# Setup one-hot build for the six small tables: separate PSUM sources for the Vector and Scalar engines, with the matching TensorE order and semaphores

A Trainium2 kernel in raw Bass, reviewed for correctness before it was run.

## The reference

~~~python
import numpy as np
import jax
import jax.numpy as jnp
def _softmax(x, axis=-1):
    return jax.nn.softmax(x, axis=axis)
def _gelu(x):
    return jax.nn.gelu(x, approximate=True)
def _silu(x):
    return jax.nn.silu(x)
def _sigmoid(x):
    return jax.nn.sigmoid(x)
def _layernorm(x, axis=-1, eps=1e-05):
    m = jnp.mean(x, axis=axis, keepdims=True)
    v = jnp.var(x, axis=axis, keepdims=True)
    return (x - m) / jnp.sqrt(v + eps)
def _scatter_add(tgt, idx, src, axis=0):
    return tgt.at[idx].add(src)
def _segment_sum(src, seg, n):
    return jax.ops.segment_sum(src, seg, n)
kernel_name = 'mk_dlrm_tower_d1_rec_r8_6d1f04'
def setup_inputs(seed: int=0):
    np.random.seed(seed)
    _w = jnp.asarray
    def _rec_inputs():
        import jax
        import jax.numpy as jnp
        _tk = jax.random.key(seed)
        ids = jnp.stack([jax.random.randint(jax.random.fold_in(_tk, 200 + f), (2048,), 0, v, jnp.int32) for f, v in enumerate([1250, 125000, 1000, 1250, 12500, 1000, 1000, 12500, 12500, 1250, 1000, 1250, 12500, 1000, 1000, 12500, 1250, 12500, 1250, 12500, 1000, 1250, 1000, 1000, 1000, 1250])], axis=1)
        tbl_0 = 0.05 * jax.random.normal(jax.random.fold_in(_tk, 500 + 0), (1250, 128), jnp.float32)
        tbl_1 = 0.05 * jax.random.normal(jax.random.fold_in(_tk, 500 + 1), (125000, 128), jnp.float32)
        tbl_2 = 0.05 * jax.random.normal(jax.random.fold_in(_tk, 500 + 2), (1000, 128), jnp.float32)
        tbl_3 = 0.05 * jax.random.normal(jax.random.fold_in(_tk, 500 + 3), (1250, 128), jnp.float32)
        tbl_4 = 0.05 * jax.random.normal(jax.random.fold_in(_tk, 500 + 4), (12500, 128), jnp.float32)
        tbl_5 = 0.05 * jax.random.normal(jax.random.fold_in(_tk, 500 + 5), (1000, 128), jnp.float32)
        tbl_6 = 0.05 * jax.random.normal(jax.random.fold_in(_tk, 500 + 6), (1000, 128), jnp.float32)
        tbl_7 = 0.05 * jax.random.normal(jax.random.fold_in(_tk, 500 + 7), (12500, 128), jnp.float32)
        tbl_8 = 0.05 * jax.random.normal(jax.random.fold_in(_tk, 500 + 8), (12500, 128), jnp.float32)
        tbl_9 = 0.05 * jax.random.normal(jax.random.fold_in(_tk, 500 + 9), (1250, 128), jnp.float32)
        tbl_10 = 0.05 * jax.random.normal(jax.random.fold_in(_tk, 500 + 10), (1000, 128), jnp.float32)
        tbl_11 = 0.05 * jax.random.normal(jax.random.fold_in(_tk, 500 + 11), (1250, 128), jnp.float32)
        tbl_12 = 0.05 * jax.random.normal(jax.random.fold_in(_tk, 500 + 12), (12500, 128), jnp.float32)
        tbl_13 = 0.05 * jax.random.normal(jax.random.fold_in(_tk, 500 + 13), (1000, 128), jnp.float32)
        tbl_14 = 0.05 * jax.random.normal(jax.random.fold_in(_tk, 500 + 14), (1000, 128), jnp.float32)
        tbl_15 = 0.05 * jax.random.normal(jax.random.fold_in(_tk, 500 + 15), (12500, 128), jnp.float32)
        tbl_16 = 0.05 * jax.random.normal(jax.random.fold_in(_tk, 500 + 16), (1250, 128), jnp.float32)
        tbl_17 = 0.05 * jax.random.normal(jax.random.fold_in(_tk, 500 + 17), (12500, 128), jnp.float32)
        tbl_18 = 0.05 * jax.random.normal(jax.random.fold_in(_tk, 500 + 18), (1250, 128), jnp.float32)
        tbl_19 = 0.05 * jax.random.normal(jax.random.fold_in(_tk, 500 + 19), (12500, 128), jnp.float32)
        tbl_20 = 0.05 * jax.random.normal(jax.random.fold_in(_tk, 500 + 20), (1000, 128), jnp.float32)
        tbl_21 = 0.05 * jax.random.normal(jax.random.fold_in(_tk, 500 + 21), (1250, 128), jnp.float32)
        tbl_22 = 0.05 * jax.random.normal(jax.random.fold_in(_tk, 500 + 22), (1000, 128), jnp.float32)
        tbl_23 = 0.05 * jax.random.normal(jax.random.fold_in(_tk, 500 + 23), (1000, 128), jnp.float32)
        tbl_24 = 0.05 * jax.random.normal(jax.random.fold_in(_tk, 500 + 24), (1000, 128), jnp.float32)
        tbl_25 = 0.05 * jax.random.normal(jax.random.fold_in(_tk, 500 + 25), (1250, 128), jnp.float32)
        _rk = jax.random.fold_in(_tk, 7)
        r_dense_features = -0.000520686 + 1.00062 * jax.random.normal(jax.random.fold_in(_rk, 101), (2048, 128), jnp.float32)
        W_top1 = 0.0405887 * jax.random.normal(jax.random.fold_in(_tk, 801), (607, 512), jnp.float32)
        W_top2 = 0.0441942 * jax.random.normal(jax.random.fold_in(_tk, 802), (512, 256), jnp.float32)
        W_top3 = 0.0625 * jax.random.normal(jax.random.fold_in(_tk, 803), (256, 1), jnp.float32)
        b_top1 = jnp.zeros((512,), jnp.float32)
        b_top2 = jnp.zeros((256,), jnp.float32)
        return (r_dense_features, ids, tbl_0, tbl_1, tbl_2, tbl_3, tbl_4, tbl_5, tbl_6, tbl_7, tbl_8, tbl_9, tbl_10, tbl_11, tbl_12, tbl_13, tbl_14, tbl_15, tbl_16, tbl_17, tbl_18, tbl_19, tbl_20, tbl_21, tbl_22, tbl_23, tbl_24, tbl_25, W_top1, b_top1, W_top2, b_top2, W_top3)
    r_dense_features, ids, tbl_0, tbl_1, tbl_2, tbl_3, tbl_4, tbl_5, tbl_6, tbl_7, tbl_8, tbl_9, tbl_10, tbl_11, tbl_12, tbl_13, tbl_14, tbl_15, tbl_16, tbl_17, tbl_18, tbl_19, tbl_20, tbl_21, tbl_22, tbl_23, tbl_24, tbl_25, W_top1, b_top1, W_top2, b_top2, W_top3 = _rec_inputs()
    def _L0_rec_setup():
        import jax, jax.numpy as jnp
        import numpy as np
        F = 26
        B, D = (2048, 128)
        _IU0, _IU1 = np.triu_indices(F + 1, k=1)
        _IU0 = jnp.asarray(_IU0)
        _IU1 = jnp.asarray(_IU1)
        key = jax.random.key(seed)
        k1, k2 = jax.random.split(key)
        dense_features = jax.random.normal(k1, (B, D), dtype=jnp.float32)
        sparse_features = jax.random.normal(k2, (B, F, D), dtype=jnp.float32)
        return {'dense_features': dense_features, 'sparse_features': sparse_features}
    _L0_rec_all = _L0_rec_setup()
    _L0_rec_in = {k: v for k, v in _L0_rec_all.items() if k in ()}
    del _L0_rec_all
    return {'r_dense_features': r_dense_features, 'ids': ids, 'tbl_0': tbl_0, 'tbl_1': tbl_1, 'tbl_2': tbl_2, 'tbl_3': tbl_3, 'tbl_4': tbl_4, 'tbl_5': tbl_5, 'tbl_6': tbl_6, 'tbl_7': tbl_7, 'tbl_8': tbl_8, 'tbl_9': tbl_9, 'tbl_10': tbl_10, 'tbl_11': tbl_11, 'tbl_12': tbl_12, 'tbl_13': tbl_13, 'tbl_14': tbl_14, 'tbl_15': tbl_15, 'tbl_16': tbl_16, 'tbl_17': tbl_17, 'tbl_18': tbl_18, 'tbl_19': tbl_19, 'tbl_20': tbl_20, 'tbl_21': tbl_21, 'tbl_22': tbl_22, 'tbl_23': tbl_23, 'tbl_24': tbl_24, 'tbl_25': tbl_25, 'W_top1': W_top1, 'b_top1': b_top1, 'W_top2': W_top2, 'b_top2': b_top2, 'W_top3': W_top3}
def reference(r_dense_features, ids, tbl_0, tbl_1, tbl_2, tbl_3, tbl_4, tbl_5, tbl_6, tbl_7, tbl_8, tbl_9, tbl_10, tbl_11, tbl_12, tbl_13, tbl_14, tbl_15, tbl_16, tbl_17, tbl_18, tbl_19, tbl_20, tbl_21, tbl_22, tbl_23, tbl_24, tbl_25, W_top1, b_top1, W_top2, b_top2, W_top3):
    import jax
    import jax.numpy as jnp
    def _L0_rec_ref(dense_features, sparse_features):
        import jax, jax.numpy as jnp
        import numpy as np
        F = 26
        B, D = (2048, 128)
        _IU0, _IU1 = np.triu_indices(F + 1, k=1)
        _IU0 = jnp.asarray(_IU0)
        _IU1 = jnp.asarray(_IU1)
        combined = jnp.concatenate([dense_features[:, None, :], sparse_features], axis=1)
        interactions = jnp.einsum('bfd,bgd->bfg', combined, combined)
        interactions_flat = interactions[:, _IU0, _IU1]
        return jnp.concatenate([dense_features, interactions_flat], axis=1)
    e = jnp.stack([tbl_0[ids[:, 0]], tbl_1[ids[:, 1]], tbl_2[ids[:, 2]], tbl_3[ids[:, 3]], tbl_4[ids[:, 4]], tbl_5[ids[:, 5]], tbl_6[ids[:, 6]], tbl_7[ids[:, 7]], tbl_8[ids[:, 8]], tbl_9[ids[:, 9]], tbl_10[ids[:, 10]], tbl_11[ids[:, 11]], tbl_12[ids[:, 12]], tbl_13[ids[:, 13]], tbl_14[ids[:, 14]], tbl_15[ids[:, 15]], tbl_16[ids[:, 16]], tbl_17[ids[:, 17]], tbl_18[ids[:, 18]], tbl_19[ids[:, 19]], tbl_20[ids[:, 20]], tbl_21[ids[:, 21]], tbl_22[ids[:, 22]], tbl_23[ids[:, 23]], tbl_24[ids[:, 24]], tbl_25[ids[:, 25]]], axis=1)
    z = _L0_rec_ref(r_dense_features, e)
    z = z.reshape(z.shape[0], -1)
    h = jnp.concatenate([z, r_dense_features], axis=1)
    h = jnp.maximum(h @ W_top1 + b_top1, 0.0)
    h = jnp.maximum(h @ W_top2 + b_top2, 0.0)
    y = h @ W_top3
    return y
_drawn_inputs = setup_inputs
def setup_inputs(seed=0):
    import zlib
    import numpy as np
    out = dict(_drawn_inputs(seed))
    spreads = {'b_top1': (0.0, 0.1), 'b_top2': (0.0, 0.1)}
    factors = {}
    for name, (base, spread) in spreads.items():
        noise = np.random.default_rng([zlib.crc32(name.encode()), seed]).standard_normal(out[name].shape)
        drawn = base * np.exp(spread * noise) if base else spread * noise
        out[name] = jnp.asarray(drawn.astype(out[name].dtype))
    for name, factor in factors.items():
        out[name] = (out[name] * factor).astype(out[name].dtype)
    return out
~~~

## The kernel before

This version failed with a data race:

~~~text
PsumBankConflict: PSUM bank conflict (core 0): DVE READ(ids_ps) and the earlier Activation READ(ids_ps) both use PSUM bank 6, partitions 0-31, and nothing orders them: the earlier instruction is Activation instruction #7 and engine DVE is only synchronized with Activation instructions through #0. Two engines may not access one 2048-byte PSUM bank within the same 32-partition quadrant at the same time, reads included and whether or not their bytes overlap (here partitions 0-124 on Activation and 0-124 on DVE): the bank is one single-ported RAM per partition and the hardware does not arbitrate. On trn2 the NEFF runs to completion and NRT reports TRAINIUM_NC_ERROR_TYPE_PSUM_COLLISION (NRT_EXEC_COMPLETED_WITH_ERR, code 1004), a colliding read can return corrupted data and a colliding Activation or DVE write is mostly dropped; measured for every pairing of a PE write, an Activation read or write and a DVE read or write in one block, clean across quadrants and across banks. Order the two with a semaphore wait, or put them on different banks. (neuron-cc's scheduler fences such pairs, in a pass concourse does not run; Tile serializes the accesses to each PSUM bank.)
Prior Instruction I-2647 : ACT Activation out=[dt.float32@h2_set:[[512, 125], [1, 512]]] in=[dt.float32@ids_ps_set:[[512, 125], [1, 512]], dt.float32@minus_row_set+5:[[8, 125], [1, 1]], 1, 0] func=ActivationFunctionType.Square  update:S[apart_ready]++1
[cut]
~~~

~~~python
from contextlib import ExitStack
import concourse.bass as bass
from concourse import mybir
ALU = mybir.AluOpType
ACT = mybir.ActivationFunctionType
F32 = mybir.dt.float32
BF16 = mybir.dt.bfloat16
F32R = mybir.dt.float32r
I32 = mybir.dt.int32
U32 = mybir.dt.uint32
P = 128
BATCH = 2048
DIM = 128
TABLES = 26
FEATS = TABLES + 1
FEATS_PAD = 32
LEFT = FEATS - 1
PAIRS = FEATS * (FEATS - 1) // 2
H1, H2 = 512, 256
TILES = BATCH // P
DUOS = TILES // 2
COLS = 2 * P
LANES = 4
QT = P // LANES
QD = 2 * QT
QB = 4
DOT_BANKS = QT // QB
STAT = (LANES - 1) * FEATS_PAD + LEFT
PICK_SETS = [(5, 6), (13, 14), (23, 24)]
PICKED = [f for s in PICK_SETS for f in s]
SETS = len(PICK_SETS)
PICKS = len(PICKED)
PICK_ROWS = 1000
PICK_CHUNKS = 8
PICK_K = PICK_ROWS // PICK_CHUNKS
PARTS = 2
HIGH_BITS = -(1 << 12)
GATHERED = [f for f in range(TABLES) if f not in PICKED]
SLOTS = [0] + [f + 1 for f in GATHERED]
ROW_BUFS = 4
TB = 4
FEAT_BATCHES = -(-len(SLOTS) // TB)
TURN_BATCHES = -(-(LEFT // 2) // TB)
PCHUNKS = 3
PK = PAIRS // PCHUNKS
L1_STEP = TURN_BATCHES + PCHUNKS
L2_STEP = L1_STEP + H1 // P
L3_STEP = L2_STEP + H2 // P
TAIL_STEPS = L3_STEP + 1
PICK_PIECES = 4
DVE_CHUNKS = 4
BUILD_PIECES = 4
assert PK * PCHUNKS == PAIRS and PICK_K * PICK_CHUNKS == PICK_ROWS
assert FEAT_BATCHES % 2 == 0 and TAIL_STEPS % 2 == 0 and LEFT % 2 == 0
def runs(features):
    found = []
    for at, f in enumerate(features):
        if found and f == found[-1][1] + found[-1][2]:
            found[-1][2] += 1
        else:
            found.append([at, f, 1])
    return found
def pair_base(b):
    return b * (FEATS - 1) - b * (b - 1) // 2
def build(nc, dense, ids, tables, W1, b1, W2, b2, W3, out):
    with ExitStack() as ctx:
        def sb(name, shape, dt=F32):
            return ctx.enter_context(nc.sbuf_tensor(name, shape, dt))
        def ps(name, shape):
            return ctx.enter_context(nc.psum_tensor(name, shape, F32))
        def sem(name):
            return ctx.enter_context(nc.semaphore(name))
        idx = sb("idx", [P, ROW_BUFS, TABLES], I32)
        rows = sb("rows", [P, ROW_BUFS, len(SLOTS), DIM])
        feats = sb("feats", [P, 2, P, FEATS_PAD])
        dots = sb("dots", [P, LEFT, QD])
        pairs = sb("pairs", [QD, LANES, PAIRS])
        pairs_t = sb("pairs_t", [PK, PCHUNKS, COLS])
        dense_t = sb("dense_t", [P, 2, LANES, 2, QT])
        h1 = sb("h1", [P, H1 // P, COLS])
        h2 = sb("h2", [P, H2 // P, COLS])
        narrow = sb("narrow", [P, BATCH])
        y = narrow[FEATS_PAD:FEATS_PAD + 1, :]
        ids_t = narrow[0:2 * PICKS, 0:BATCH // 2].bitcast(BF16)
        spread = narrow[0:2 * PICKS, BATCH // 2:BATCH // 2 + PICKS * P // 2].bitcast(BF16).rearrange("k (t p) -> k t p", t=PICKS)
        ident = sb("ident", [P, P])
        w1_dense = sb("w1_dense", [P, H1])
        w1_dense2 = h1[:, 0:2, :].rearrange("p c s -> p (c s)")
        w1_pairs = sb("w1_pairs", [PK, PCHUNKS, H1])
        w2 = sb("w2", [P, H1 // P, H2])
        w3 = sb("w3", [P, H2 // P])
        bias1 = sb("bias1", [P, H1 // P])
        bias2 = sb("bias2", [P, H2 // P])
        parts = sb("parts", [PICK_K, PICKS, PARTS, PICK_CHUNKS, DIM], F32R)
        onehot = sb("onehot", [PICK_K, 2, PICK_CHUNKS, 2 * COLS], F32R)
        scratch = [feats[0:PICK_K, n // 4, n % 4 * QT:(n % 4 + 1) * QT, :].rearrange("k (c s) f -> k c (s f)", c=PICK_CHUNKS)
                   for n in range(8)]
        stage, high = scratch[0:PICKS], scratch[PICKS:PICKS + 2]
        apart = [h1[0:PICK_K, 2:4, :].rearrange("k c s -> k (c s)"), h2[0:PICK_K, 0:2, :].rearrange("k c s -> k (c s)")]
        spare = dots[:, :, :].rearrange("p b q -> p (b q)")
        ids_all = spare[:, 0:TILES * TABLES].bitcast(I32).rearrange("p (t f) -> p t f", t=TILES)
        spare = spare[:, TILES * TABLES:]
        ids_hl = spare[:, 0:TILES * 2 * PICKS].rearrange("p (t f) -> p t f", t=TILES)
        ids_hi = spare[:, TILES * 2 * PICKS:TILES * 3 * PICKS].bitcast(BF16)[:, 0:TILES * PICKS].rearrange("p (t f) -> p t f", t=TILES)
        row_int = sb("row_int", [P, PICK_CHUNKS], I32)
        row_of = sb("row_of", [P, PICK_CHUNKS])
        minus_row = sb("minus_row", [P, PICK_CHUNKS])
        feat_ps = [ps(f"feat_ps{k}", [P, TB, P]) for k in range(2)]
        dot_ps = [ps(f"dot_ps{k}", [P, QB, P]) for k in range(2)]
        tail_ps = [ps(f"tail_ps{k}", [P, TB, P]) for k in range(2)]
        ids_ps = ps("ids_ps", [P, 2 * COLS])
        pick_ps = ps("pick_ps", [P, 2, COLS])
        idx_in = [sem(f"idx_in{i}") for i in range(ROW_BUFS)]
        dense_in = [sem(f"dense_in{i}") for i in range(ROW_BUFS)]
        rows_in = [sem(f"rows_in{i}") for i in range(ROW_BUFS)]
        sp_passed = sem("sp_passed")
        pool_passed = sem("pool_passed")
        pe_passed = sem("pe_passed")
        w1_in = sem("w1_in")
        w1p_in = sem("w1p_in")
        w2_in = sem("w2_in")
        small_in = sem("small_in")
        ids_in = sem("ids_in")
        table_in = [sem(f"table_in{n}") for n in range(PICKS)]
        ident_zero = sem("ident_zero")
        ident_ready = sem("ident_ready")
        spread_zero = sem("spread_zero")
        spread_half = sem("spread_half")
        spread_ready = sem("spread_ready")
        row_int_ready = sem("row_int_ready")
        row_of_ready = sem("row_of_ready")
        minus_row_ready = sem("minus_row_ready")
        apart_ready = sem("apart_ready")
        act_onehot_ready = sem("act_onehot_ready")
        feats_zero = sem("feats_zero")
        w1_summed = sem("w1_summed")
        ids_hi_ready = sem("ids_hi_ready")
        ids_hl_ready = sem("ids_hl_ready")
        ids_turned = sem("ids_turned")
        ids_t_ready = sem("ids_t_ready")
        high_ready = sem("high_ready")
        high_cut = sem("high_cut")
        low_cut = sem("low_cut")
        feat_done = sem("feat_done")
        dot_done = sem("dot_done")
        tail_done = sem("tail_done")
        spread_done = sem("spread_done")
        pick_done = sem("pick_done")
        feat_out = [sem("feat_out_dve"), sem("feat_out_act")]
        dot_out = sem("dot_out")
        tail_out = [sem("tail_out_act"), sem("tail_out_dve")]
        onehot_ready = sem("onehot_ready")
        pick_out = sem("pick_out")
        y_out = sem("y_out")
        y_v = y.rearrange("o (u i q j) -> o u j i q", u=DUOS, i=2, j=LANES)
        ids_v = ids.rearrange("(g i p) f -> p g i f", p=P, i=ROW_BUFS)
        dense_v = dense.rearrange("(g i p) d -> p g i d", p=P, i=ROW_BUFS)
        block = ctx.enter_context(nc.Block())
        @block.sync
        def _(sp):
            def load_tile(g, i):
                sp.dma_start(idx[:, i, :], ids_v[:, g, i, :] if isinstance(g, int) else
                             ids_v[:, bass.ds(g, 1), i, :].rearrange("p g f -> p (g f)")).then_inc(idx_in[i], 16)
                sp.dma_start(rows[:, i, 0, :], dense_v[:, g, i, :] if isinstance(g, int) else
                             dense_v[:, bass.ds(g, 1), i, :].rearrange("p g d -> p (g d)")).then_inc(dense_in[i], 16)
            def load_table(n):
                sp.dma_start(stage[n], tables[PICKED[n]].rearrange("(k c) d -> k c d", c=PICK_CHUNKS)).then_inc(table_in[n], 16)
            load_tile(0, 0)
            sp.dma_start(ids_all, ids.rearrange("(t p) f -> p t f", p=P)).then_inc(ids_in, 16)
            for n in range(PICKS):
                load_table(n)
                if n + 1 < ROW_BUFS:
                    load_tile(0, n + 1)
            sp.dma_start(w1_pairs[:, :, :], W1[DIM:DIM + PAIRS, :].rearrange("(c k) n -> k c n", c=PCHUNKS)).then_inc(w1p_in, 16)
            sp.dma_start(w2[:, :, :], W2.rearrange("(c k) n -> k c n", k=P)).then_inc(w2_in, 16)
            with sp.Fori(1, TILES // ROW_BUFS) as g:
                for i in range(ROW_BUFS):
                    sp.wait_ge(feat_done, g * (ROW_BUFS * FEAT_BATCHES) + (i + 1 - ROW_BUFS) * FEAT_BATCHES)
                    sp.sem_inc(sp_passed, 1)
                    load_tile(g, i)
            sp.wait_ge(tail_out[1], DUOS * (TAIL_STEPS // 2) + 1)
            sp.dma_start(out.rearrange("(o s) one -> o (s one)", o=1), y).then_inc(y_out, 16)
            sp.wait_ge(y_out, 16)
        @block.gpsimd
        def _(pool):
            def gather_tile(i):
                for slot, f in enumerate(GATHERED):
                    pool.indirect_dma_start(
                        out=rows[:, i, 1 + slot, :], out_offset=None, in_=tables[f][:, :],
                        in_offset=bass.IndirectOffsetOnAxis(ap=idx[:, i, f:f + 1].bitcast(U32), axis=0),
                    ).then_inc(rows_in[i], 16)
            nc.gpsimd.memset(ident[:, :], 0.0).then_inc(ident_zero, 1)
            nc.gpsimd.memset(spread, 0.0).then_inc(spread_zero, 1)
            nc.gpsimd.iota(row_int[:, :], pattern=[[1, PICK_CHUNKS]], base=0, channel_multiplier=PICK_CHUNKS
                           ).then_inc(row_int_ready, 1)
            pool.wait_ge(ident_zero, 1)
            nc.gpsimd.affine_select(out=ident[:, :], in_=ident[:, :], compare_op=ALU.not_equal, fill=1.0,
                                    base=0, pattern=[[-1, P]], channel_multiplier=1).then_inc(ident_ready, 1)
            for part, before, after in ((0, spread_zero, spread_half), (1, spread_half, spread_ready)):
                pool.wait_ge(before, 1)
                nc.gpsimd.affine_select(out=spread, in_=spread, compare_op=ALU.not_equal, fill=1.0,
                                        base=-part * PICKS, pattern=[[-1, PICKS], [0, P]], channel_multiplier=1
                                        ).then_inc(after, 1)
            for i in range(ROW_BUFS):
                pool.wait_ge(idx_in[i], 16)
                gather_tile(i)
            with pool.Fori(1, TILES // ROW_BUFS) as g:
                for i in range(ROW_BUFS):
                    pool.wait_ge(idx_in[i], (g + 1) * 16)
                    pool.wait_ge(feat_done, g * (ROW_BUFS * FEAT_BATCHES) + (i + 1 - ROW_BUFS) * FEAT_BATCHES)
                    pool.sem_inc(pool_passed, 1)
                    gather_tile(i)
        @block.tensor
        def _(pe):
            def feat_batch(g, buf, b):
                if b == 0:
                    pe.wait_ge(dense_in[buf], (g + 1) * 16)
                    pe.wait_ge(rows_in[buf], (g + 1) * (16 * len(GATHERED)))
                n = buf * FEAT_BATCHES + b
                pe.wait_ge(feat_out[b % 2], g * (ROW_BUFS * FEAT_BATCHES // 2) + n // 2 + 1)
                for s in range(b * TB, min(b * TB + TB, len(SLOTS))):
                    mm = pe.transpose(feat_ps[b % 2][:, s % TB, :], rows[:, buf, s, :], ident[:, :])
                mm.then_inc(feat_done, 1)
            def dot_tile(g, duo, i, next_tile):
                buf = 2 * duo + i
                pe.wait_ge(feat_out[0], g * (ROW_BUFS * FEAT_BATCHES // 2) + (buf + 1) * (FEAT_BATCHES // 2) + 1)
                pe.wait_ge(feat_out[1], g * (ROW_BUFS * FEAT_BATCHES // 2) + (buf + 1) * (FEAT_BATCHES // 2) + 1)
                pe.wait_ge(pick_out, g * (2 * SETS) + (duo + 1) * SETS + 1)
                for k in range(DOT_BANKS):
                    pe.wait_ge(dot_out, g * (ROW_BUFS * DOT_BANKS) + buf * DOT_BANKS + k + 1)
                    for n in range(QB):
                        x = feats[:, i, (k * QB + n) * LANES:(k * QB + n + 1) * LANES, :]
                        mm = pe.matmul(dot_ps[k % 2][0:STAT, n, 0:LANES * LEFT], x.rearrange("d s f -> d (s f)")[:, 1:1 + STAT],
                                       x[:, :, 0:LEFT], start=True, stop=True)
                    mm.then_inc(dot_done, 1)
                    if next_tile and k < FEAT_BATCHES:
                        feat_batch(*next_tile, k)
            def spread_ids(u, before, k):
                pe.wait_ge(onehot_ready, before + k + 1)
                pe.sem_inc(pe_passed, 1)
                for t in range(2):
                    cols = slice(u * COLS, (u + 1) * COLS) if isinstance(u, int) else bass.ds(u * COLS, COLS)
                    mm = pe.matmul(ids_ps[:, t * COLS:(t + 1) * COLS], spread[:, 2 * k + t, :], ids_t[:, cols],
                                   start=True, stop=True)
                mm.then_inc(spread_done, 1)
            def pick(duo, before, k, pieces=range(PICK_PIECES)):
                for piece in pieces:
                    if piece == 0:
                        pe.wait_ge(onehot_ready, before + k + 2)
                        pe.wait_ge(pick_out, before + k + 1)
                    t, half = piece // 2, piece % 2
                    for c in range(half * PICK_CHUNKS // 2, (half + 1) * PICK_CHUNKS // 2):
                        for part in range(PARTS):
                            mm = pe.matmul(pick_ps[:, t, :], parts[:, 2 * k + t, part, c, :],
                                           onehot[:, (duo * SETS + k) % 2, c, t * COLS:(t + 1) * COLS],
                                           start=(c == 0 and part == 0), stop=(c == PICK_CHUNKS - 1 and part == PARTS - 1))
                    if piece == PICK_PIECES - 1:
                        mm.then_inc(pick_done, 1)
            def tail_free(g, duo, step):
                pe.wait_ge(tail_out[step % 2], g * TAIL_STEPS + duo * (TAIL_STEPS // 2) + step // 2 + 1)
            def tail_whole(g, duo, steps):
                pe.wait_ge(tail_out[0], g * TAIL_STEPS + duo * (TAIL_STEPS // 2) + (steps + 1) // 2 + 1)
                pe.wait_ge(tail_out[1], g * TAIL_STEPS + duo * (TAIL_STEPS // 2) + steps // 2 + 1)
            def turn(g, duo, m):
                if m == 0:
                    pe.wait_ge(dot_out, g * (ROW_BUFS * DOT_BANKS) + 2 * (duo + 1) * DOT_BANKS + 2)
                tail_free(g, duo, m)
                for h in range(m * TB, min(m * TB + TB, LEFT // 2)):
                    mm = pe.transpose(tail_ps[m % 2][:, h % TB, 0:STAT], dots[0:STAT, 2 * h:2 * h + 2, :], ident[0:STAT, 0:STAT])
                mm.then_inc(tail_done, 1)
            def turn_back(g, duo, c):
                if c == 0:
                    tail_whole(g, duo, TURN_BATCHES)
                m = TURN_BATCHES + c
                tail_free(g, duo, m)
                pe.sem_inc(pe_passed, 1)
                to = tail_ps[m % 2][0:PK, :, :].rearrange("p t s -> p (t s)")
                for j in range(LANES):
                    mm = pe.transpose(to[:, j * QD:(j + 1) * QD], pairs[:, j, c * PK:(c + 1) * PK], ident[0:QD, 0:QD])
                mm.then_inc(tail_done, 1)
            def layer1(g, duo):
                tail_whole(g, duo, L1_STEP)
                for n in range(H1 // P):
                    m = L1_STEP + n
                    tail_free(g, duo, m)
                    to, cols = tail_ps[m % 2][:, 0:2, :], slice(n * P, (n + 1) * P)
                    pe.matmul(to, w1_dense[:, cols], dense_t[:, duo, :, :, :].rearrange("d j i q -> d (j i q)"), start=True, stop=False)
                    for c in range(PCHUNKS):
                        mm = pe.matmul(to, w1_pairs[:, c, cols], pairs_t[:, c, :], start=False, stop=(c == PCHUNKS - 1))
                    mm.then_inc(tail_done, 1)
            def layer2(g, duo):
                tail_whole(g, duo, L2_STEP)
                for n in range(H2 // P):
                    m = L2_STEP + n
                    for c in range(H1 // P):
                        mm = pe.matmul(tail_ps[m % 2][:, 0:2, :], w2[:, c, n * P:(n + 1) * P], h1[:, c, :],
                                       start=(c == 0), stop=(c == H1 // P - 1))
                    mm.then_inc(tail_done, 1)
            def layer3(g, duo):
                tail_whole(g, duo, L3_STEP)
                for c in range(H2 // P):
                    mm = pe.matmul(tail_ps[L3_STEP % 2][0:1, 0:2, :], w3[:, c:c + 1], h2[:, c, :],
                                   start=(c == 0), stop=(c == H2 // P - 1))
                mm.then_inc(tail_done, 1)
            def step(g, duo, ahead):
                u, other, before = g * 2 + duo + 1, 1 - duo, g * (2 * SETS) + (duo + 1) * SETS
                def picks(k, *pieces):
                    if ahead:
                        pick(other, before, k, pieces)
                if ahead:
                    spread_ids(u, before, 0)
                dot_tile(g, duo, 0, (g, 2 * duo + 1))
                if ahead:
                    spread_ids(u, before, 1)
                dot_tile(g, duo, 1, (g + duo, 2 * other) if ahead else None)
                if ahead:
                    spread_ids(u, before, 2)
                picks(0, 0, 1)
                turn(g, duo, 0)
                turn(g, duo, 1)
                picks(0, 2)
                turn(g, duo, 2)
                turn(g, duo, 3)
                picks(0, 3)
                turn_back(g, duo, 0)
                turn_back(g, duo, 1)
                picks(1, 0)
                turn_back(g, duo, 2)
                picks(1, 1, 2)
                layer1(g, duo)
                picks(1, 3)
                layer2(g, duo)
                picks(2, 0, 1, 2, 3)
                layer3(g, duo)
            pe.sem_inc(pick_done, 2)
            pe.wait_ge(ident_ready, 1)
            pe.wait_ge(ids_hl_ready, 2)
            for m in range(TILES // TB):
                if m >= 2:
                    pe.wait_ge(ids_t_ready, m - 1)
                for t in range(TB):
                    mm = pe.transpose(tail_ps[m % 2][0:2 * PICKS, t, :], ids_hl[:, m * TB + t, :], ident[:, :])
                mm.then_inc(ids_turned, 1)
            pe.wait_ge(ids_t_ready, TILES // TB)
            pe.wait_ge(spread_ready, 1)
            spread_ids(0, 0, 0)
            for k in range(SETS):
                pe.wait_ge(act_onehot_ready, k + 1)
                if k + 1 < SETS:
                    spread_ids(0, 0, k + 1)
                pe.wait_ge(high_cut, 2 * (k + 1))
                pe.wait_ge(low_cut, 2 * (k + 1))
                pick(0, 0, k)
            pe.wait_ge(feats_zero, 1)
            pe.wait_ge(w1_summed, 1)
            pe.wait_ge(w1p_in, 16)
            pe.wait_ge(w2_in, 16)
            pe.wait_ge(small_in, 48)
            for b in range(FEAT_BATCHES):
                feat_batch(0, 0, b)
            with pe.Fori(0, DUOS // 2 - 1) as g:
                step(g, 0, True)
                step(g, 1, True)
            step(DUOS // 2 - 1, 0, True)
            step(DUOS // 2 - 1, 1, False)
        def feat_views(i, b):
            features = SLOTS[b * TB:b * TB + TB]
            for at, f, n in runs(features):
                yield feats[:, i, :, f:f + n].rearrange("d s f -> d f s"), feat_ps[b % 2][:, at:at + n, :]
        def dot_views(i, k, j):
            at, low = i * QT + k * QB, FEATS_PAD * j
            return (dots[low:low + LEFT, :, at:at + QB],
                    dot_ps[k % 2][low:low + LEFT, :, j * LEFT:(j + 1) * LEFT].rearrange("a n b -> a b n"))
        def turn_views(m):
            for b in range(2 * m * TB, min(2 * m * TB + 2 * TB, LEFT)):
                low = QD * (b % 2)
                src = tail_ps[m % 2][low:low + QD, (b // 2) % TB, :].rearrange("p (j a) -> p j a", j=LANES)
                yield pairs[:, :, pair_base(b):pair_base(b) + LEFT - b], src[:, :, b:LEFT]
        def turn_back_views(m):
            return pairs_t[:, m - TURN_BATCHES, :], tail_ps[m % 2][0:PK, 0:2, :].rearrange("p t s -> p (t s)")
        def layer_views(m):
            src = tail_ps[m % 2][:, 0:2, :].rearrange("p t s -> p (t s)")
            if m < L2_STEP:
                n = m - L1_STEP
                return h1[:, n, :], src, bias1[:, n:n + 1]
            n = m - L2_STEP
            return h2[:, n, :], src, bias2[:, n:n + 1]
        @block.vector
        def _(dve):
            def features(g, buf, b):
                dve.wait_ge(feat_done, g * (ROW_BUFS * FEAT_BATCHES) + buf * FEAT_BATCHES + b + 1)
                i = buf % 2
                if b == 0:
                    nc.vector.tensor_copy(dense_t[:, buf // 2, :, i, :], feat_ps[0][:, 0, :].rearrange("d (q j) -> d j q", j=LANES))
                for to, src in feat_views(i, b):
                    last = nc.vector.tensor_copy(to, src)
                last.then_inc(feat_out[0], 1)
            def build_onehot(duo, before, k, chunks, final=PICK_CHUNKS - 1):
                for c in chunks:
                    if c == 0:
                        dve.wait_ge(spread_done, before + k + 1)
                        dve.wait_ge(pick_done, before + k + 1)
                    last = nc.vector.tensor_scalar(onehot[:, (duo * SETS + k) % 2, c, :], ids_ps[0:PICK_K, :],
                                                   row_of[0:PICK_K, c:c + 1], None, ALU.is_equal)
                    if c == final:
                        last.then_inc(onehot_ready, 1)
            def tail(g, duo, m):
                dve.wait_ge(tail_done, g * (2 * TAIL_STEPS) + duo * TAIL_STEPS + m + 1)
                if m < TURN_BATCHES:
                    for to, src in turn_views(m):
                        last = nc.vector.tensor_copy(to, src)
                elif m < L1_STEP:
                    last = nc.vector.tensor_copy(*turn_back_views(m))
                elif m < L3_STEP:
                    to, src, bias = layer_views(m)
                    last = nc.vector.tensor_scalar(to, src, bias, 0.0, ALU.add, ALU.max)
                else:
                    u = g * 2 + duo
                    to = y_v[:, u, :, :, :] if isinstance(u, int) else \
                        y_v[:, bass.ds(u, 1), :, :, :].rearrange("o u j i q -> o (u j) i q")
                    src = tail_ps[m % 2][0:1, 0:2, :].rearrange("o t s -> o (t s)")
                    last = nc.vector.tensor_copy(to, src.rearrange("o (j i q) -> o j i q", j=LANES, i=2))
                last.then_inc(tail_out[1], 1)
            def step(g, duo, ahead):
                other, before = 1 - duo, g * (2 * SETS) + (duo + 1) * SETS
                for i, follows in ((0, (g, 2 * duo + 1)), (1, (g + duo, 2 * other) if ahead else None)):
                    for b in range(0, FEAT_BATCHES, 2):
                        if follows:
                            features(*follows, b)
                        if ahead:
                            build_onehot(other, before, i, range(b * PICK_CHUNKS // FEAT_BATCHES, (b + 2) * PICK_CHUNKS // FEAT_BATCHES))
                for m in range(1, TAIL_STEPS, 2):
                    tail(g, duo, m)
                    piece = (m - TURN_BATCHES + 1) // 2
                    if ahead and 0 <= piece < BUILD_PIECES:
                        build_onehot(other, before, 2, range(piece * PICK_CHUNKS // BUILD_PIECES, (piece + 1) * PICK_CHUNKS // BUILD_PIECES))
            for s in (feat_out[0], tail_out[1], onehot_ready):
                dve.sem_inc(s, 1)
            dve.wait_ge(row_int_ready, 1)
            nc.vector.tensor_copy(row_of[:, :], row_int[:, :]).then_inc(row_of_ready, 1)
            nc.vector.tensor_scalar(minus_row[:, :], row_int[:, :], -1.0, None, ALU.mult).then_inc(minus_row_ready, 1)
            dve.wait_ge(ids_in, 16)
            for k, (f, _) in enumerate(PICK_SETS):
                last = nc.vector.tensor_copy(ids_hi[:, :, 2 * k:2 * k + 2], ids_all[:, :, f:f + 2])
            last.then_inc(ids_hi_ready, 1)
            dve.wait_ge(ids_hi_ready, 1)
            nc.vector.tensor_copy(ids_hl[:, :, 0:PICKS], ids_hi[:, :, :]).then_inc(ids_hl_ready, 1)
            for k, (f, _) in enumerate(PICK_SETS):
                last = nc.vector.tensor_tensor(ids_hl[:, :, PICKS + 2 * k:PICKS + 2 * k + 2], ids_all[:, :, f:f + 2],
                                               ids_hi[:, :, 2 * k:2 * k + 2], ALU.subtract)
            last.then_inc(ids_hl_ready, 1)
            for m in range(TILES // TB):
                dve.wait_ge(ids_turned, m + 1)
                nc.vector.tensor_copy(ids_t[:, m * TB * P:(m + 1) * TB * P],
                                      tail_ps[m % 2][0:2 * PICKS, :, :].rearrange("p t s -> p (t s)")).then_inc(ids_t_ready, 1)
            dve.wait_ge(row_of_ready, 1)
            for k in range(SETS):
                build_onehot(0, 0, k, range(DVE_CHUNKS), DVE_CHUNKS - 1)
                for n in (2 * k, 2 * k + 1):
                    dve.wait_ge(table_in[n], 16)
                    if k:
                        dve.wait_ge(high_cut, n - 1)
                        dve.wait_ge(low_cut, n - 1)
                    nc.vector.tensor_scalar(high[n % 2].bitcast(I32), stage[n].bitcast(I32), HIGH_BITS, None,
                                            ALU.bitwise_and).then_inc(high_ready, 1)
                for n in (2 * k, 2 * k + 1):
                    dve.wait_ge(high_ready, n + 1)
                    nc.vector.tensor_tensor(parts[:, n, 1, :, :], stage[n], high[n % 2], ALU.subtract).then_inc(low_cut, 1)
            dve.wait_ge(low_cut, PICKS)
            dve.wait_ge(high_cut, PICKS)
            nc.vector.memset(feats[:, :, :, FEATS:FEATS_PAD], 0.0).then_inc(feats_zero, 1)
            dve.wait_ge(w1_in, 32)
            nc.vector.tensor_tensor(w1_dense[:, :], w1_dense[:, :], w1_dense2, ALU.add).then_inc(w1_summed, 1)
            for b in range(0, FEAT_BATCHES, 2):
                features(0, 0, b)
            with dve.Fori(0, DUOS // 2 - 1) as g:
                step(g, 0, True)
                step(g, 1, True)
            step(DUOS // 2 - 1, 0, True)
            step(DUOS // 2 - 1, 1, False)
        @block.scalar
        def _(act):
            def features(g, buf, b):
                act.wait_ge(feat_done, g * (ROW_BUFS * FEAT_BATCHES) + buf * FEAT_BATCHES + b + 1)
                for to, src in feat_views(buf % 2, b):
                    last = nc.scalar.copy(to, src)
                last.then_inc(feat_out[1], 1)
            def tile_dots(g, duo, i, next_tile):
                for k in range(DOT_BANKS):
                    act.wait_ge(dot_done, g * (ROW_BUFS * DOT_BANKS) + (2 * duo + i) * DOT_BANKS + k + 1)
                    for j in range(LANES):
                        last = nc.scalar.copy(*dot_views(i, k, j))
                    last.then_inc(dot_out, 1)
                    if next_tile and k < FEAT_BATCHES and k % 2 == 1:
                        features(*next_tile, k)
            def picked(before, k):
                act.wait_ge(pick_done, before + k + 3)
                f = 1 + PICK_SETS[k][0]
                nc.scalar.copy(feats[:, :, :, f:f + 2].rearrange("d i s f -> d f i s"),
                               pick_ps[:, :, :].rearrange("d f (i s) -> d f i s", i=2)).then_inc(pick_out, 1)
            def tail(g, duo, *steps):
                for m in steps:
                    act.wait_ge(tail_done, g * (2 * TAIL_STEPS) + duo * TAIL_STEPS + m + 1)
                    if m < TURN_BATCHES:
                        for to, src in turn_views(m):
                            last = nc.scalar.copy(to, src)
                    elif m < L1_STEP:
                        last = nc.scalar.copy(*turn_back_views(m))
                    else:
                        to, src, bias = layer_views(m)
                        last = nc.scalar.activation(to, src, ACT.Relu, bias=bias)
                    last.then_inc(tail_out[0], 1)
            def step(g, duo, ahead):
                before = g * (2 * SETS) + (duo + 1) * SETS
                tile_dots(g, duo, 0, (g, 2 * duo + 1))
                tile_dots(g, duo, 1, (g + duo, 2 - 2 * duo) if ahead else None)
                tail(g, duo, 0, 2)
                if ahead:
                    picked(before, 0)
                tail(g, duo, 4, 6, 8, 10)
                if ahead:
                    picked(before, 1)
                tail(g, duo, 12)
                if ahead:
                    picked(before, 2)
            act.dma_start(w1_dense[:, :], W1[0:DIM, :]).then_inc(w1_in, 16)
            act.dma_start(w1_dense2, W1[DIM + PAIRS:, :]).then_inc(w1_in, 16)
            with nc.allow_non_contiguous_dma(reason="1024 words of biases and of the last layer"):
                act.dma_start(bias1[:, :], b1.rearrange("(c p) -> p c", p=P)).then_inc(small_in, 16)
                act.dma_start(bias2[:, :], b2.rearrange("(c p) -> p c", p=P)).then_inc(small_in, 16)
                act.dma_start(w3[:, :], W3.rearrange("(c p) one -> p (c one)", p=P)).then_inc(small_in, 16)
            for s, n in ((feat_out[1], 1), (dot_out, 2), (tail_out[0], 1), (pick_out, 1)):
                act.sem_inc(s, n)
            act.wait_ge(minus_row_ready, 1)
            for k in range(SETS):
                act.wait_ge(spread_done, k + 1)
                if k >= 2:
                    act.wait_ge(pick_done, k + 1)
                for c in range(DVE_CHUNKS, PICK_CHUNKS, 2):
                    for e in (c, c + 1):
                        nc.scalar.activation(apart[e % 2], ids_ps[0:PICK_K, :], ACT.Square, bias=minus_row[0:PICK_K, e:e + 1]
                                             ).then_inc(apart_ready, 1)
                    for e in (c, c + 1):
                        act.wait_ge(apart_ready, k * (PICK_CHUNKS - DVE_CHUNKS) + e - DVE_CHUNKS + 1)
                        last = nc.scalar.activation(onehot[:, k % 2, e, :], apart[e % 2], ACT.Relu, bias=1.0, scale=-1.0)
                last.then_inc(act_onehot_ready, 1)
                for n in (2 * k, 2 * k + 1):
                    act.wait_ge(high_ready, n + 1)
                    nc.scalar.copy(parts[:, n, 0, :, :], high[n % 2]).then_inc(high_cut, 1)
            act.wait_ge(feats_zero, 1)
            for k in range(SETS):
                picked(0, k)
            for b in range(1, FEAT_BATCHES, 2):
                features(0, 0, b)
            with act.Fori(0, DUOS // 2 - 1) as g:
                step(g, 0, True)
                step(g, 1, True)
            step(DUOS // 2 - 1, 0, True)
            step(DUOS // 2 - 1, 1, False)
_TABLE_NAMES = [f"tbl_{f}" for f in range(TABLES)]
def kernel(**inputs):
    import numpy as _np
    import concourse.bacc as _bacc
    from concourse.bass_utils import run_bass_kernel_spmd as _run
    nc = _bacc.Bacc("TRN2", target_bir_lowering=False, num_devices=1)
    arrays, d = {}, {}
    for name in ["r_dense_features", "ids", *_TABLE_NAMES, "W_top1", "b_top1", "W_top2", "b_top2", "W_top3"]:
        a = _np.ascontiguousarray(inputs[name])
        arrays["in_" + name] = a
        d[name] = nc.dram_tensor("in_" + name, a.shape, mybir.dt.from_np(a.dtype), kind="ExternalInput").ap()
    out = nc.dram_tensor("out_y", (BATCH, 1), F32, kind="ExternalOutput").ap()
    build(nc, d["r_dense_features"], d["ids"], [d[t] for t in _TABLE_NAMES], d["W_top1"], d["b_top1"], d["W_top2"],
          d["b_top2"], d["W_top3"], out)
    return _run(nc, [arrays], core_ids=[0]).results[0]["out_y"]
~~~

## The change

In the setup phase, VectorE and ScalarE share the building of each one-hot set, four chunks each. They used to read the broadcast ids from one PSUM bank, `ids_ps`. The change gives ScalarE its own copy: TensorE repeats the id broadcast into the two `tail_ps` banks, which are otherwise idle from the end of the id transposes and their copies until the main loop, and signals it with `act_spread_done`. VectorE keeps `ids_ps`, so the two engines read in parallel from different banks, and TensorE can fill ScalarE's first two sets ahead of time.

~~~diff
--- before.py
+++ after.py
@@ -144,8 +144,9 @@
         feat_done = sem("feat_done")
         dot_done = sem("dot_done")
         tail_done = sem("tail_done")
         spread_done = sem("spread_done")
+        act_spread_done = sem("act_spread_done")
         pick_done = sem("pick_done")
         feat_out = [sem("feat_out_dve"), sem("feat_out_act")]
         dot_out = sem("dot_out")
         tail_out = [sem("tail_out_act"), sem("tail_out_dve")]
@@ -331,8 +332,13 @@
                 picks(1, 3)
                 layer2(g, duo)
                 picks(2, 0, 1, 2, 3)
                 layer3(g, duo)
+            def spread_for_act(k):
+                to = tail_ps[k % 2].rearrange("p t s -> p (t s)")
+                for t in range(2):
+                    mm = pe.matmul(to[:, t * COLS:(t + 1) * COLS], spread[:, 2 * k + t, :], ids_t[:, 0:COLS], start=True, stop=True)
+                mm.then_inc(act_spread_done, 1)
             pe.sem_inc(pick_done, 2)
             pe.wait_ge(ident_ready, 1)
             pe.wait_ge(ids_hl_ready, 2)
             for m in range(TILES // TB):
@@ -343,12 +349,16 @@
                 mm.then_inc(ids_turned, 1)
             pe.wait_ge(ids_t_ready, TILES // TB)
             pe.wait_ge(spread_ready, 1)
             spread_ids(0, 0, 0)
+            spread_for_act(0)
+            spread_for_act(1)
             for k in range(SETS):
-                pe.wait_ge(act_onehot_ready, k + 1)
                 if k + 1 < SETS:
                     spread_ids(0, 0, k + 1)
+                pe.wait_ge(act_onehot_ready, k + 1)
+                if k + 2 < SETS:
+                    spread_for_act(k + 2)
                 pe.wait_ge(high_cut, 2 * (k + 1))
                 pe.wait_ge(low_cut, 2 * (k + 1))
                 pick(0, 0, k)
             pe.wait_ge(feats_zero, 1)
@@ -532,14 +542,14 @@
             for s, n in ((feat_out[1], 1), (dot_out, 2), (tail_out[0], 1), (pick_out, 1)):
                 act.sem_inc(s, n)
             act.wait_ge(minus_row_ready, 1)
             for k in range(SETS):
-                act.wait_ge(spread_done, k + 1)
+                act.wait_ge(act_spread_done, k + 1)
                 if k >= 2:
                     act.wait_ge(pick_done, k + 1)
                 for c in range(DVE_CHUNKS, PICK_CHUNKS, 2):
                     for e in (c, c + 1):
-                        nc.scalar.activation(apart[e % 2], ids_ps[0:PICK_K, :], ACT.Square, bias=minus_row[0:PICK_K, e:e + 1]
+                        nc.scalar.activation(apart[e % 2], tail_ps[k % 2][0:PICK_K, :, :].rearrange("k t s -> k (t s)"), ACT.Square, bias=minus_row[0:PICK_K, e:e + 1]
                                              ).then_inc(apart_ready, 1)
                     for e in (c, c + 1):
                         act.wait_ge(apart_ready, k * (PICK_CHUNKS - DVE_CHUNKS) + e - DVE_CHUNKS + 1)
                         last = nc.scalar.activation(onehot[:, k % 2, e, :], apart[e % 2], ACT.Relu, bias=1.0, scale=-1.0)
~~~

## The check

The check is the build for the chip, then a run in the instruction-level simulator with its race detector on. The run must end, and the outputs must be finite and agree with the reference within bounds. The ways it can end:

A. it passes
B. a data race: two accesses to the same memory (SBUF, PSUM or DRAM) that nothing orders, a PSUM bank conflict among them
C. a semaphore race: a wait that different increments can meet, or an increment or clear that is not ordered with a wait and can change what the wait sees
D. deadlock or hang: instructions wait on each other for ever, whether the build finds the cycle, the simulator stops, or the run times out
E. NaN or inf turns up in an output or on the way
F. wrong values: finite, but they differ from the reference by more than the check allows
G. a read of memory that was never written or still holds another tile's data, or an access out of bounds
H. the build refuses the kernel: no space, an operand or instruction that the hardware rules do not allow, or a check of the builder such as low-precision accumulation
I. the chip stops the program with an error

## The review, before the run

**The reported conflict.** After the change only VectorE reads `ids_ps` (`build_onehot`), while ScalarE's Square reads `tail_ps[k % 2]`. Each PSUM tensor is 512 fp32 per partition, which is one bank, and there are eight of them. The Trainium skill's PSUM page forbids two engines in one bank and quadrant at once, even for two reads. That pairing is gone here.

**`tail_ps` over setup.**
- The id transposes write both banks and VectorE copies them out. `pe.wait_ge(ids_t_ready, TILES // TB)` closes all four copies before `spread_for_act(0)` and `(1)`.
- `spread_for_act(2)` rewrites bank 0 after `act_onehot_ready >= 1`. ScalarE raises that on its last Relu of set 0, after its own `apart_ready` waits covered all four Squares.
- Bank 1 (set 1) and bank 0 (set 2) are released by `act_onehot_ready >= 2` and `>= 3`. TensorE takes both before the first `turn`, so the initial `tail_out` credits expose no stale reader.
- In the main loop even steps are ScalarE on bank 0 and odd steps are VectorE on bank 1. `TAIL_STEPS` is 14, so the parity holds across duos.

**`ids_ps`.** `spread_ids(0, 0, k + 1)` no longer follows the ScalarE wait. It still waits `onehot_ready >= k + 2`, which is one initial credit plus VectorE's sets 0 to k. VectorE is now the only reader, so this is enough.

**Counts.**
- `act_spread_done` reaches 1, 2, 3 against waits of 1, 2, 3.
- `spread_done` still ends setup at 3, so the loop's first wait, `before + k + 1 = 4`, is unchanged.
- `pick_done` starts at 2. ScalarE's and VectorE's set-2 waits for 3 mean that pick 0 is done.

**Deadlock.**
- Set 2's ScalarE spread is issued in TensorE trip 0, before any pick.
- `pick(0, 0, 1)` waits `pick_out >= 2`, which needs `feats_zero`, all six `low_cut` and `high_cut`, and every one-hot set.
- VectorE's set 2 needs `spread_done >= 3`. `spread_ids(0, 0, 2)` comes before that pick, so the chain resolves.

**SBUF reuse.**
- `apart[0]` is `h1[:, 2:4]`, disjoint from `w1_dense2` in `h1[:, 0:2]`. `apart[1]` is `h2`. The layers write these after TensorE has taken `act_onehot_ready >= 3`.
- One-hot slots are reused behind `pick_done`. Slot 1's first loop build waits for 4, so pick 1 has finished.
- `y` is partition 32 of `narrow`, clear of `ids_t` and `spread` on partitions 0–11.

**Shapes and numerics.**
- The new matmul is bf16 `[12,128]` by `[12,256]` into 256 fp32 columns, twice, the same as `spread_ids`. All 125 partitions and 512 columns that Square reads are written.
- The ids are split into a bf16 high part and a small remainder, so their sum is exact.
- Squared differences stay below 10^6, and `relu(1 - d^2)` is exactly 0 or 1.

**Least trust.**
- `tail_ps[k % 2].rearrange(...)` calls `rearrange` on the PSUM tensor itself. Elsewhere the kernel indexes an on-chip tensor first, as in `dots[:, :, :].rearrange`. If the tensor object lacks the method, the build stops there. The method is described on tensors as well, so this is probably accepted.
- Square for chunk 6 rewrites `apart[0]` with no wait on the Relu of chunk 4 that reads it. Both are on ScalarE, whose queue is a strict FIFO, so the earlier read streams ahead of the later write. The read-after-write direction is covered by `apart_ready`. VectorE's code does wait on its own `low_cut` before rewriting `high`, so a stricter detector could object here.

The earlier version stopped at its first shared read, so the rest of this setup path has not been shown to run. The trace finds no unordered cross-engine pair in it.

Chances: A 62%, B 15%, C 2%, D 4%, E 1%, F 3%, G 1%, H 11%, I 1%.

Forecast: A.

## The result

The version failed with a data race.

~~~text
RaceCondition: Single-core race (core 0)
WRITE(h1) without proper synchronization with prior op READ(h1) which is Activation instruction #8, but this WRITE is only synchronized with Activation instructions through #7.
Prior Instruction I-2655 : ACT Activation wait:S[apart_ready]>=1 out=[dt.float32r@onehot_set+2048:[[8192, 125], [1, 512]]] in=[dt.float32@h1_set+512:[[1024, 125], [1, 512]], 1, -1, 0] func=ActivationFunctionType.Relu 
Current Instruction I-2658 : ACT Activation out=[dt.float32@h1_set+512:[[1024, 125], [1, 512]]] in=[dt.float32@tail_ps0_set:[[512, 125], [1, 512]], dt.float32@minus_row_set+6:[[8, 125], [1, 1]], 1, 0] func=ActivationFunctionType.Square  update:S[apart_ready]++1
~~~

## The repair

A later version passed the same check. Against the failing version:

~~~diff
--- before.py
+++ after.py
@@ -49,6 +49,7 @@
 TAIL_STEPS = L3_STEP + 1
 PICK_PIECES = 4
 DVE_CHUNKS = 4
+ACT_CHUNKS = PICK_CHUNKS - DVE_CHUNKS
 BUILD_PIECES = 4
 assert PK * PCHUNKS == PAIRS and PICK_K * PICK_CHUNKS == PICK_ROWS
 assert FEAT_BATCHES % 2 == 0 and TAIL_STEPS % 2 == 0 and LEFT % 2 == 0
@@ -355,7 +356,7 @@
             for k in range(SETS):
                 if k + 1 < SETS:
                     spread_ids(0, 0, k + 1)
-                pe.wait_ge(act_onehot_ready, k + 1)
+                pe.wait_ge(act_onehot_ready, (k + 1) * ACT_CHUNKS)
                 if k + 2 < SETS:
                     spread_for_act(k + 2)
                 pe.wait_ge(high_cut, 2 * (k + 1))
@@ -548,12 +549,15 @@
                     act.wait_ge(pick_done, k + 1)
                 for c in range(DVE_CHUNKS, PICK_CHUNKS, 2):
                     for e in (c, c + 1):
+                        n = k * ACT_CHUNKS + e - DVE_CHUNKS
+                        if n >= 2:
+                            act.wait_ge(act_onehot_ready, n - 1)
                         nc.scalar.activation(apart[e % 2], tail_ps[k % 2][0:PICK_K, :, :].rearrange("k t s -> k (t s)"), ACT.Square, bias=minus_row[0:PICK_K, e:e + 1]
                                              ).then_inc(apart_ready, 1)
                     for e in (c, c + 1):
-                        act.wait_ge(apart_ready, k * (PICK_CHUNKS - DVE_CHUNKS) + e - DVE_CHUNKS + 1)
-                        last = nc.scalar.activation(onehot[:, k % 2, e, :], apart[e % 2], ACT.Relu, bias=1.0, scale=-1.0)
-                last.then_inc(act_onehot_ready, 1)
+                        act.wait_ge(apart_ready, k * ACT_CHUNKS + e - DVE_CHUNKS + 1)
+                        nc.scalar.activation(onehot[:, k % 2, e, :], apart[e % 2], ACT.Relu, bias=1.0, scale=-1.0
+                                             ).then_inc(act_onehot_ready, 1)
                 for n in (2 * k, 2 * k + 1):
                     act.wait_ge(high_ready, n + 1)
                     nc.scalar.copy(parts[:, n, 0, :, :], high[n % 2]).then_inc(high_cut, 1)
~~~

## Which parts matter

Each of these was run through the same check:

- only the part of the repair at lines 52 to 52 (from `BUILD_PIECES = 4`) of the failing version: failed with a data race, as before
- the repair without its part at lines 358 to 358 (from `pe.wait_ge(act_onehot_ready, k + 1)`) of the failing version: failed with a data race ("PsumBankConflict: PSUM bank conflict (core 0): PE WRITE(tail_ps0) and the earlier Activation READ(tail_ps0) both use PSUM bank 4, partitions 0-31, and nothing orders them: the earlier instruction is Activation instruction #11 and engine PE is only synchronized with Activation instructions through #8. Two engines may not access one 2048-byte PSUM bank within the same 32-partition quadrant at the same time, reads included and whether or not their bytes overlap (here partitions 0-124 on Activation and 0-127 on PE): the bank is one single-ported RAM per part")
- the repair without its part at lines 551 to 551 (from `nc.scalar.activation(apart[e % 2], tail_ps[k % 2][0:PICK_K, :, :].rear`) of the failing version: failed with a data race, as before
- the repair without its part at lines 554 to 556 (from `act.wait_ge(apart_ready, k * (PICK_CHUNKS - DVE_CHUNKS) + e - DVE_CHUN`) of the failing version: deadlocked ("DeadlockException: Deadlock detected! / simulate(): machine quiescent with 15 timeline(s) still parked — deadlock: /   core 0 I-2271: parked on SemWait { wait: SyncWait { sync_type: semaphore, id: 143, ant_name: Some("high_cut"), wait_mode: sem_ge_imm, wait_value: Some(1), wait_reg: None }, receive_overhead_ns: 11 }")

## Why

**The fault.** ScalarE builds chunks 4 to 7 of each one-hot set in two passes, through the two scratch buffers `apart[0]` and `apart[1]`. Inside `for c in range(DVE_CHUNKS, PICK_CHUNKS, 2):` the order for set 0 is Square 4, Square 5, Relu 4, Relu 5, Square 6, Square 7, Relu 6, Relu 7. Square `e` writes `apart[e % 2]` and Relu `e` reads it.

The only direct waits of ScalarE on its own work are those on `apart_ready`. They put each Relu after its Square (write, then read). No line puts Square 6 after Relu 4 (read, then write again), although both use `apart[0]`.

**How the message comes about.** `apart[0]` is `h1[0:PICK_K, 2:4, :]`, which starts at element 2 × 256 = 512; the tool prints `h1_set+512`. The prior instruction writes `onehot_set+2048`, which is 4 × 512, so it is Relu 4 of set 0; its wait `S[apart_ready]>=1` agrees. The current instruction has bias `minus_row_set+6`, so it is Square 6.

The earlier run's message numbers Square 5 (`minus_row_set+5`) as Activation #7. Relu 4 follows it as #8, Relu 5 as #9 and Square 6 as #10. The newest completion ScalarE has waited for is `apart_ready` at 2, raised by Square 5. That is "only synchronized with Activation instructions through #7", one short of Relu 4.

The change did not create this gap. The writes, reads and waits on `apart` were the same before (only Square's source moved); that run stopped at the bank 6 conflict on `ids_ps`. The bank separation stays in the passing version.

**The repair.** With `n` counting ScalarE chunks over all sets, Square `n` overwrites the buffer last read by Relu `n - 2`. Each Relu now raises `act_onehot_ready`, so that Relu brings the count to `n - 1`. The new line `act.wait_ge(act_onehot_ready, n - 1)` waits for exactly that: 1 before Square 6 and 2 before Square 7. Since `n` runs on across sets, it also covers the Squares of chunks 4 and 5 in sets 1 and 2. This is a real completion order, so it cures the missing edge.

**What the runs of parts decide.**
- The constant `ACT_CHUNKS` alone changes nothing: data race as before.
- Without the wait before Square, the race is as before. This is the line that removes it.
- Without the increment on every Relu, the run deadlocks. The waiter, Square 6 on `act_onehot_ready >= 1`, stands before the holder, the Relu of chunk 7 whose `last.then_inc(act_onehot_ready, 1)` raises it, on the same engine. ScalarE parks there and never reaches its `high_cut` copies. The printed wait, `high_cut` at 1, matches VectorE's `dve.wait_ge(high_cut, n - 1)` at `n = 2`, further down the chain. TensorE's wait for 4 could not be met either, with at most 3 increments.
- Without the rescaled TensorE wait, `k + 1` = 1 is met by Relu 4 (#8) alone. `spread_for_act(2)` then rewrites bank 4 while set 0's Square 7 (#11) may still read it. This line keeps the old meaning of the semaphore; it does not itself cure the `h1` race.

**Not settled.** Which later pairs the checker would also have reported in the failing version is not run. What the extra waits cost in time is not shown.

## On a chip

Probably only the checker objects: Relu 5, a whole 512-element instruction, lies between Relu 4's read and Square 6's write, and the Trainium skill's "ScalarE: Activation LUTs" page gives about 93 ns of overlap between back-to-back ACTIVATEs against 0.833 ns per element. That is an inference; nothing shown measures a read followed by a write of the same bytes on one ScalarE queue without a wait.

## The review in hindsight

The review found the exact pair and then talked itself out of it. It wrote "Square for chunk 6 rewrites `apart[0]` with no wait on the Relu of chunk 4 that reads it", and closed it with "Both are on ScalarE, whose queue is a strict FIFO, so the earlier read streams ahead of the later write." It gave B 15% and forecast A.

The unchecked step is that FIFO order counts as order for this detector. The code spoke against it in two places. ScalarE already waits on its own `apart_ready` before each Relu, so the code does not trust queue order for a write followed by a read. VectorE waits on its own `low_cut` before rewriting `high`, the same read-then-rewrite pattern; the review cited that line and still set the gap aside as something "a stricter detector could object" to. Its closing test, "no unordered cross-engine pair", left out same-engine pairs, which is where the fault lay.

Its account of the banks stands: the passing version keeps the split. Its other doubt, `rearrange` called directly on the PSUM tensor, is closed by the run, which got past the build.

## What to carry to other kernels

When a scratch buffer is used again, write down both edges: the reader waits for the writer, and the next writer waits for every earlier reader. Here the race detector asked for the second edge although both instructions sit on one engine's queue. When a semaphore goes from one increment per set to one per chunk, rescale every wait on it: here one stale wait gave a PSUM bank conflict, and one stale increment gave a deadlock. After a first race is repaired, read the code behind it afresh, because the earlier run stopped before reaching it.
